# A change to a kernel

A Trainium2 kernel in raw Bass. Each change is traced through the code before it is run; then its result is given, and at the end why.

## The inputs

From the reference program:

~~~python
kernel_name = 'mk_conv_preact_d4_conv_nchw384_r2_eb9fee'
~~~

The reference program's inputs, by name, type and shape:

~~~text
x: float32 [2, 192, 64, 64]
L0_conv_w_qkv: float32 [576, 192]
L0_conv_w_dw3: float32 [576, 1, 3, 3]
L0_conv_w_dw5: float32 [576, 1, 5, 5]
L0_conv_w_dw7: float32 [576, 1, 7, 7]
L0_conv_w_pconv: float32 [576, 1728]
L0_conv_w_proj: float32 [192, 192]
L0_conv_temperature: float32 [8, 1, 1]
L0_conv_attn_scales: float32 [3]
L1_conv_w_qkv: float32 [576, 192]
L2_conv_W_proj: float32 [416, 192]
L2_conv_b_proj: float32 [416]
L2_conv_A_log: float32 [192, 16]
L2_conv_D: float32 [192]
L2_conv_dt_bias: float32 [192]
L2_conv_W_out: float32 [192, 192]
L2_conv_b_out: float32 [192]
L3_conv_w: float32 [192, 1, 7, 7]
L3_conv_b: float32 [192]
~~~

## The kernel

This version passes the check below. Parts that the changes do not touch are left out, as marked.

~~~python
import concourse.bass as bass
from concourse import mybir
from contextlib import ExitStack
F32 = mybir.dt.float32
BF16 = mybir.dt.bfloat16
F16 = mybir.dt.float16
ALU = mybir.AluOpType
ACT = mybir.ActivationFunctionType
AX = mybir.AxisListType.X
B, C, H, W = 2, 192, 64, 64
HW = H * W
HC = C // 2
# ... lines 13 to 17 left out
NT = 3
# ... lines 19 to 26 left out
SHIFTED = [0, 1, 2, 5, 6, 7]
# ... lines 28 to 32 left out
N_STATE = 16
CH = 1024
POOL_STATES = [2, 6, 10, 14]
VECTOR_STATES = [n for n in range(N_STATE) if n not in POOL_STATES]
class Arena:
    def __init__(self, mem, size):
        self.mem, self.size, self.at = mem, size, 0
    def take(self, *dims):
        n = 1
        for d in dims:
            n *= d
        v = self.mem[:, self.at:self.at + n]
        self.at += n
        assert self.at <= self.size, (self.at, self.size)
        if len(dims) == 2:
            v = v.rearrange("p (a b) -> p a b", a=dims[0])
        if len(dims) == 3:
            v = v.rearrange("p (a b c) -> p a b c", a=dims[0], b=dims[1])
        return v
    def take16(self, *dims, dt=BF16):
        n = 1
        for d in dims:
            n *= d
        v = self.mem[:, self.at:self.at + n // 2].bitcast(dt)
        self.at += n // 2
        assert self.at <= self.size
        if len(dims) == 2:
            v = v.rearrange("p (a b) -> p a b", a=dims[0])
        if len(dims) == 3:
            v = v.rearrange("p (a b c) -> p a b c", a=dims[0], b=dims[1])
        return v
# ... lines 64 to 81 left out
def build(nc, inp, out):
    with ExitStack() as ctx:
        SIZE = 53100
        mem = ctx.enter_context(nc.sbuf_tensor("mem", [128, SIZE], F32))
        ps = ctx.enter_context(nc.psum_tensor("ps", [128, 8, 512], F32))
        n_sem = [0]
# ... lines 88 to 93 stand in the diff
        def dram(name, shape):
            return nc.dram_tensor(name, shape, F32).ap()
        base_d = nc.dram_tensor("base_phases", [QKV, TAPROWS, PITCH], F16).ap()
        d_dram = nc.dram_tensor("depthwise_out", [3 * QKV, PHASES, 4 * BLOCKS], F16).ap()
        planes_d = nc.dram_tensor("l3_planes", [B, C, TAPROWS, 2 * PLANE], F16).ap()
        conv_d = dram("l3_conv", [B, C, HW])
        x2 = dram("x_after_1", [B, C, HW])
        xin = inp["x"].rearrange("b c h w -> b c (h w)")
        xout = out.rearrange("b c h w -> b c (h w)")
        ar = Arena(mem, SIZE)
# ... lines 104 to 114 left out
        ar = fresh()
        xt = ar.take(NT, HW)
# ... lines 117 to 121 left out
def group_norm(nc, sem, ar, ps, inp, layer, ident, xt, x_dram=None, dst=None, phased=None, apply=True,
# ... lines 123 to 134 left out
    (loaded, consts, stat_done, chain, averaged, rooted, ready, normed) = sem.norm
    steps = NT * 8 + NT + 1 + 4 + 7
    dst = xt if dst is None else dst
    L = layer
# ... lines 139 to 141 left out
    with nc.Block() as block:
        @block.sync
        def _(sp):
            if x_dram is not None:
                for t in range(NT):
                    for p0, b, c0, n in pieces(t):
                        sp.dma_start(xt[p0:p0 + n, t, :], x_dram[b, c0:c0 + n, :]).then_inc(loaded[t], 16)
            if L == 0:
                sp.dma_start(ident, inp["ident"]).then_inc(consts, 16)
            sp.dma_start(gm, inp["gmat"]).then_inc(consts, 16)
            if more_sp is not None:
                more_sp(sp)
        if more_pool is not None:
            @block.gpsimd
            def _(pool):
                more_pool(pool)
        @block.vector
        def _(dve):
            n = [steps * L]
            def step(ins):
                ins.then_inc(chain, 1)
                n[0] += 1
                dve.wait_ge(chain, n[0])
            for t in range(NT):
                if x_dram is not None:
                    dve.wait_ge(loaded[t], 16 * len(pieces(t)))
                for k in range(8):
                    last = nc.vector.bn_stats(stats[:, t * 8 + k, :], xt[:, t, 512 * k:512 * k + 512])
                    last.then_inc(chain, 1)
                    n[0] += 1
            dve.wait_ge(chain, n[0])
            for t in range(NT):
                ins = nc.vector.bn_aggr(mv[:, t, :], stats[:, t * 8:t * 8 + 8, :].rearrange("p a b -> p (a b)"))
                ins.then_inc(chain, 1)
                n[0] += 1
            dve.wait_ge(chain, n[0])
            step(nc.vector.tensor_tensor(sq[:, :, 0], mv[:, :, 0], mv[:, :, 0], ALU.mult))
# ... lines 179 to 181 left out
            step(nc.vector.tensor_tensor(msq, gst[:, :, 0], gst[:, :, 0], ALU.mult))
            step(nc.vector.tensor_tensor(var, gst[:, :, 1], msq, ALU.subtract))
# ... lines 184 to 187 left out
            step(nc.vector.tensor_tensor(sd, rs, rs, ALU.mult))
            step(nc.vector.tensor_tensor(sd, sd, var, ALU.mult))
            step(nc.vector.tensor_scalar(sd, sd, -0.5, 1.5, ALU.mult, ALU.add))
            step(nc.vector.tensor_tensor(rs, rs, sd, ALU.mult))
            step(nc.vector.tensor_tensor(nb, gst[:, :, 0], rs, ALU.mult))
            step(nc.vector.tensor_scalar(nb, nb, -1.0, None, ALU.mult))
            if phased is not None:
                for t in range(2):
                    for r in range(4):
                        o, x = by_phase(t, r)
                        nc.vector.tensor_scalar(o, x, rs[:, t:t + 1], nb[:, t:t + 1], ALU.mult, ALU.add).then_inc(normed[t], 1)
            elif apply:
                nc.vector.tensor_scalar(dst[:, 0], xt[:, 0], rs[:, 0:1], nb[:, 0:1], ALU.mult, ALU.add).then_inc(normed[0], 1)
                nc.vector.tensor_scalar(dst[:, 1], xt[:, 1], rs[:, 1:2], nb[:, 1:2], ALU.mult, ALU.add).then_inc(normed[1], 1)
        @block.tensor
        def _(pe):
            pe.wait_ge(consts, 16 * (L + 2))
            pe.wait_ge(stat_done, L + 1)
            for t in range(NT):
                last = linear(nc, ps[:, t, 0:2], gm[:, 0:192], gm[:, 192:384], 0, t, mv, 0, 2)
            last.then_inc(averaged, 1)
        @block.scalar
        def _(act):
            act.wait_ge(ready, L + 1)
            nc.scalar.activation(sd, var, ACT.Sqrt).then_inc(rooted, 1)
            act.wait_ge(chain, steps * (L + 1))
            if phased is not None:
                for r in range(4):
                    o, x = by_phase(2, r)
                    nc.scalar.activation(o, x, ACT.Identity, bias=nb[:, 2:3], scale=rs[:, 2:3]).then_inc(normed[2], 1)
            elif apply:
                nc.scalar.activation(dst[:, 2], xt[:, 2], ACT.Identity, bias=nb[:, 2:3],
                                     scale=rs[:, 2:3]).then_inc(normed[2], 1)
    return rs, nb
def layer0_depthwise(nc, sem, ar, ps, inp, xin, ident, base_d, d_dram):
    xn = ar.take(NT, HW)
    at = ar.at
    raw = ar.take(NT, HW)
    group_norm(nc, sem, ar, ps, inp, 0, ident, raw, x_dram=xin, phased=xn)
    ar.at = at
    NM, NSTB, NWIN = 5, 4, 3
    w = ar.take(3, QKV)
    stb = ar.take16(NSTB, 4, PITCH, dt=F16)
    ext = ar.take16(len(SHIFTED), 4, PITCH, dt=F16)
# ... lines 232 to 273 left out
    with nc.Block() as block:
        @block.sync
        def _(sp):
# ... lines 277 to 283 left out
            def store_shifted(m, g):
                if g in SHIFTED:
                    row = 32 + 4 * (g - 5) if g >= 5 else 44 + 4 * g
                    sp.wait_ge(ext_done, shifts_to(m, g))
                    sp.dma_start(base_d[128 * m:128 * m + width(m), row:row + 4, :].rearrange("c r n -> c (r n)"),
                                 ext[0:width(m), SHIFTED.index(g)].rearrange("p r n -> p (r n)")).then_inc(ext_stored[SHIFTED.index(g)], 16)
# ... lines 290 to 372 left out
        def _(act):
            def base(m, g):
                j = 8 * m + g
                for b in range(B):
# ... lines 377 to 380 left out
                    nc.scalar.copy(stb_part(m, g, 0, b), base_psum(m, b).rearrange("p (r n) -> p r n", r=4)).then_inc(base_hi, 1)
            def taps(n):
# ... lines 383 to 385 left out
                nc.scalar.copy(wh[n % 2][0:64 + TAPROWS, 0], w32[n % 2][0:64 + TAPROWS]).then_inc(w_hi, 1)
            def unit(n, k):
# ... lines 388 to 391 left out
                nc.scalar.copy(stg_part(n, k, 0), dw_psum(u)).then_inc(dw_hi, 1)
# ... lines 393 to 404 left out
        def _(pool):
            def shift(m, g):
                if g in SHIFTED:
                    pool.wait_ge(base_lo, 2 * (8 * m + g) + 2)
                    if m:
                        pool.wait_ge(ext_stored[SHIFTED.index(g)], 16 * m)
                    src, dst = grid(stb[0:width(m), (8 * m + g) % NSTB]), grid(ext[0:width(m), SHIFTED.index(g)])
                    if g >= 5:
                        src, dst = src[:, :, :, 0:7], dst[:, :, :, 1:8]
                    else:
                        src, dst = src[:, :, :, 1:8], dst[:, :, :, 0:7]
                    nc.gpsimd.tensor_copy(dst, src).then_inc(ext_done, 1)
            def split_taps(n):
                pool.wait_ge(w_hi, n + 1)
                q = slice(0, 64 + TAPROWS)
                nc.gpsimd.tensor_tensor(wh[n % 2][q, 1], w32[n % 2][q], wh[n % 2][q, 0], ALU.subtract).then_inc(w_lo, 1)
# ... lines 421 to 431 left out
        def _(dve):
            def base(m, g):
                for b in range(B):
                    dve.wait_ge(base_hi, 2 * (8 * m + g) + b + 1)
                    nc.vector.tensor_tensor(stb_part(m, g, 1, b), base_psum(m, b).rearrange("p (r n) -> p r n", r=4),
                                            stb_part(m, g, 0, b), ALU.subtract).then_inc(base_lo, 1)
            def unit(n, k):
                u = UPB * n + k
                dve.wait_ge(dw_hi, u + 1)
                nc.vector.tensor_tensor(stg_part(n, k, 1), dw_psum(u), stg_part(n, k, 0), ALU.subtract).then_inc(dw_lo, 1)
# ... lines 442 to 451 left out
def layer0_pointwise(nc, sem, ar, ps, inp, d_dram, gacc, vall):
# ... lines 453 to 456 left out
    ar.at = at
# ... lines 458 to 470 left out
    with nc.Block() as block:
        @block.sync
        def _(sp):
            sp.dma_start(pw32, inp["pw"]).then_inc(pw_loaded, 16)
            sp.wait_ge(pw_split, 1)
            for j in range(NJ):
                if j >= NSLOT:
                    sp.wait_ge(acc_done, 4 * (j - NSLOT + 1))
                src = d_dram[:, 2 * j:2 * j + 2, :].rearrange("c f n -> c (f n)")
                sp.dma_start(dbuf[:, j % NSLOT, 0:NK - 1], src[0:128 * (NK - 1)].rearrange("(k p) n -> p k n", p=128)
                             ).then_inc(d_loaded[j % NSLOT], 16)
                sp.dma_start(dbuf[0:64, j % NSLOT, NK - 1], src[128 * (NK - 1):3 * QKV]).then_inc(d_loaded[j % NSLOT], 16)
# ... lines 483 to 518 left out
        def _(dve):
            dve.wait_ge(pw_hi, 1)
            nc.vector.tensor_tensor(pw[:, 1], pw32, pw[:, 0], ALU.subtract).then_inc(pw_split, 1)
        @block.scalar
        def _(act):
            act.wait_ge(pw_loaded, 16)
            nc.scalar.copy(pw[:, 0], pw32).then_inc(pw_hi, 1)
            for i in range(NBLK):
                act.wait_ge(acc_done, i + 1)
                if i >= 2:
                    act.wait_ge(gram_sum, i - 1)
                bank = 2 * (i % 2)
                nc.scalar.copy(qkv[:, i % 2, 0:HALF], ps[:, bank, 0:HALF])
                nc.scalar.copy(qkv[:, i % 2, HALF:2 * C], ps[:, bank + 1, 0:2 * C - HALF])
                nc.scalar.copy(vall[:, PHASES * (i % 2) + i // 2, :], ps[:, bank + 1, 2 * C - HALF:HALF]).then_inc(qkv_out, 1)
            act.wait_ge(gram_sum, NBLK)
            for b in range(B):
                nc.scalar.copy(gacc[0:HC, 2 * b:2 * b + 2, 0:2 * HC], ps[0:HC, 4 + 2 * b, 0:4 * HC].rearrange("p (a c) -> p a c", a=2))
                nc.scalar.copy(gacc[0:HC, 2 * b:2 * b + 2, 2 * HC:3 * HC], ps[0:HC, 5 + 2 * b, 0:2 * HC].rearrange("p (a c) -> p a c", a=2))
def layer0_attention(nc, sem, ar, ps, inp, vall, ident, gacc, attn_w, xin, xt):
    x_loaded = sem("l0_x_loaded")
    attention(nc, sem, ar, ps, inp, ident, gacc, attn_w, 0, (xt, xin, x_loaded))
# ... lines 541 to 552 left out
    with nc.Block() as block:
        @block.sync
        def _(sp):
            sp.dma_start(wp[0:HC], inp["wproj0"]).then_inc(wp_loaded, 16)
# ... lines 557 to 585 left out
        def _(act):
            act.wait_ge(m_sum, 1)
            nc.scalar.copy(m0[0:HC], ps[0:HC, 0:BH, 0:C]).then_inc(m_out, 1)
            for i in range(NG):
                act.wait_ge(v_sum, i + 1)
                if i >= 2:
                    act.wait_ge(o_sum, i - 1)
                for h in range(2):
                    k = 2 * (i % 2) + h
                    ins = nc.scalar.copy(vs[0:HC, k, :].rearrange("p (n f) -> p f n", f=4),
                                         ps[0:HC, k, :].rearrange("p (f n) -> p f n", f=4))
                ins.then_inc(v_out, 1)
        @block.vector
        def _(dve):
            dve.wait_ge(x_loaded, 16 * 4)
            for i in range(NG):
                b, r, q, bank = i // 8, i // 2 % 4, i % 2, 4 + 2 * (i % 2)
                lo = 64 * b
                def part(v):
                    return v.rearrange("p (y r x f) -> p y r x f", y=16, r=4, x=8)[:, :, r, :, 4 * q:4 * q + 4]
                def summed(v):
                    return v.rearrange("p (y x f) -> p y x f", y=16, x=8)
                dve.wait_ge(o_sum, i + 1)
                nc.vector.tensor_tensor(part(xt[:, b, :]), summed(ps[:, bank, :]), part(xt[:, b, :]), ALU.add).then_inc(o_add, 1)
                nc.vector.tensor_tensor(part(xt[lo:lo + 64, 2, :]), summed(ps[lo:lo + 64, bank + 1, :]),
                                        part(xt[lo:lo + 64, 2, :]), ALU.add).then_inc(o_add, 1)
def attention(nc, sem, ar, ps, inp, ident, gacc, attn_w, layer, load=None):
# ... lines 613 to 628 left out
    eq = ar.take(BH * HD, HD)
    rank = ar.take(BH, HD)
    em = ar.take(BH, HD)
# ... lines 632 to 645 stand in the diff
    with nc.Block() as block:
        @block.sync
        def _(sp):
            sp.dma_start(bm[P_], inp["head_mask"]).then_inc(consts, 16)
            sp.dma_start(temp[P_], inp["temperature_rows"]).then_inc(consts, 16)
            sp.dma_start(scl[P_], inp["scales_rows"]).then_inc(consts, 16)
            sp.dma_start(tri[P_], inp["tri"]).then_inc(consts, 16)
            if load is not None:
                for t in range(NT):
                    for p0, b, c0, n in pieces(t):
# ... lines 656 to 690 stand in the diff
            step(V.tensor_reduce(a[P_], sc[P_].rearrange("p b (h j) -> p b j h", h=HH), AX, ALU.add))
            step(V.tensor_tensor(a[P_], a[P_], bc(rcp[P_, 0, :].unsqueeze(2), [HC, BH, HD]), ALU.mult))
            if layer == 0:
                step(V.tensor_tensor(a[P_].rearrange("p (b h) j -> p b h j", b=B), a[P_].rearrange("p (b h) j -> p b h j", b=B),
                                     bc(temp[P_].unsqueeze(1).unsqueeze(3), [HC, B, 2, HD]), ALU.mult))
            else:
                step(V.tensor_scalar(a[P_], a[P_], 1.0 / float(HW) ** 0.5, None, ALU.mult))
            step(V.tensor_reduce(mx[P_], a[P_], AX, ALU.max))
            V.tensor_tensor(em[P_], a[P_], bc(mx[P_].unsqueeze(2), [HC, BH, HD]), ALU.subtract).then_inc(centred, 1)
            if layer == 0:
                for b in range(BH):
                    ai = bc(a[P_, b, :].unsqueeze(2), [HC, HD, HD])
                    aj = bc(a[P_, b, :].unsqueeze(1), [HC, HD, HD])
                    cb, eb = cmp[P_, b * HD:(b + 1) * HD, :], eq[P_, b * HD:(b + 1) * HD, :]
                    step(V.tensor_tensor(cb, aj, ai, ALU.is_gt))
                    step(V.tensor_tensor(eb, aj, ai, ALU.is_equal))
# ... lines 707 to 713 stand in the diff
                    step(V.tensor_scalar(em[P_], rank[P_], float(top), None, ALU.is_lt))
                    step(V.tensor_tensor(em[P_], em[P_], e[P_], ALU.mult))
                else:
# ... lines 717 to 719 left out
                if layer == 0:
                    step(V.tensor_scalar(se[P_], se[P_], scl[P_, k:k + 1], None, ALU.mult))
                dst = wsum if k == 0 else em
                step(V.tensor_tensor(dst[P_], em[P_], bc(se[P_].unsqueeze(2), [HC, BH, HD]), ALU.mult))
                if k:
                    step(V.tensor_tensor(wsum[P_], wsum[P_], em[P_], ALU.add))
            for b in range(BH):
                step(V.tensor_tensor(attn_w[P_, b, :].rearrange("p (h j) -> p h j", h=HH),
                                     bc(wsum[P_, b, :].unsqueeze(1), [HC, HH, HD]),
                                     bc(bm[P_].unsqueeze(2), [HC, HH, HD]), ALU.mult))
def residual_block(nc, sem, ps, tag, xt, linear_of, x_from=None, x_to=None, xr=None, bias=None):
# ... lines 731 to 737 left out
        def _(sp):
            n_st = 0
            for i in range(NP):
                t, n0 = i // 2, (i % 2) * 2048
                if x_from is not None:
                    if i >= 2:
                        sp.wait_ge(added, 4 * (i - 1))
                    for p0, b, c0, n in pieces(t):
                        sp.dma_start(xr[p0:p0 + n, i % 2, :], x_from[b, c0:c0 + n, n0:n0 + 2048]).then_inc(loaded[i % 2], 16)
                if x_to is not None:
                    sp.wait_ge(added, 4 * (i + 1))
                    for p0, b, c0, n in pieces(t):
                        sp.dma_start(x_to[b, c0:c0 + n, n0:n0 + 2048], xt[p0:p0 + n, t, n0:n0 + 2048]).then_inc(stored, 16)
                        n_st += 1
            if n_st:
                sp.wait_ge(stored, 16 * n_st)
        @block.tensor
        def _(pe):
            for m in range(NP * 4):
                if m >= 8:
                    pe.wait_ge(added, m - 7)
                linear_of(ps[:, m % 8, :], m // 8, (m % 8) * 512).then_inc(summed, 1)
        @block.vector
        def _(dve):
            need = [0, 0]
            for m in range(NP * 4):
                i = m // 4
                if x_from is not None and m % 4 == 0:
                    need[i % 2] += 16 * len(pieces(i // 2))
                    dve.wait_ge(loaded[i % 2], need[i % 2])
                dve.wait_ge(summed, m + 1)
                o = xt[:, m // 8, (m % 8) * 512:(m % 8) * 512 + 512]
                x = o if x_from is None else xr[:, i % 2, (m % 4) * 512:(m % 4) * 512 + 512]
                if bias is None:
                    ins = nc.vector.tensor_tensor(o, ps[:, m % 8, :], x, ALU.add)
                else:
                    ins = nc.vector.scalar_tensor_tensor(out=o, in0=ps[:, m % 8, :], scalar=bias[:, m // 8:m // 8 + 1],
                                                         in1=x, op0=ALU.add, op1=ALU.add)
                ins.then_inc(added, 1)
def layer1(nc, sem, ar, ps, inp, xt_, x2, ident, gacc, attn_w):
    xn = ar.take(NT, HW)
    at = ar.at
    group_norm(nc, sem, ar, ps, inp, 1, ident, xt_, dst=xn)
    ar.at = at
    SRC = [0, 2, 1]
    NB = HW // 128
# ... lines 784 to 796 left out
    def parts(b):
# ... lines 798 to 800 left out
    with nc.Block() as block:
        @block.sync
        def _(sp):
            sp.dma_start(wqk[:, 0, :], inp["w1qk"][0:128, :]).then_inc(wload, 16)
            sp.dma_start(wqk[0:64, 1, :], inp["w1qk"][128:192, :]).then_inc(wload, 16)
            sp.dma_start(wv[0:HC], inp["w1v"]).then_inc(wload, 16)
        @block.tensor
        def _(pe):
            for k in range(NB + 1):
# ... lines 810 to 815 left out
                if k >= 1:
                    j = k - 1
                    pe.wait_ge(tout, j + 1)
                    for b in range(B):
                        for rb, x0, _, n in parts(b):
# ... lines 821 to 827 left out
            for b in range(B):
                for rb, _, c0, n in parts(b):
# ... lines 830 to 851 left out
        def _(act):
            for k in range(NB):
                act.wait_ge(tsum, k + 1)
                nc.scalar.copy(xt[:, k % 2, :], ps[:, k % 2, 0:2 * C]).then_inc(tout, 1)
            act.wait_ge(xxsum, 1)
            nc.scalar.copy(xx.rearrange("p (b r) c -> p b r c", b=B)[:, :, 0, :],
                           ps[:, 2, 0:2 * C].rearrange("p (b c) -> p b c", b=B)).then_inc(xxout, 1)
            nc.scalar.copy(xx.rearrange("p (b r) c -> p b r c", b=B)[0:64, :, 1, :],
                           ps[0:64, 3, 0:2 * C].rearrange("p (b c) -> p b c", b=B)).then_inc(xxout, 1)
            act.wait_ge(tts, 1)
            nc.scalar.copy(tt.rearrange("p (b r) c -> p b r c", b=B)[:, :, 0, :],
                           ps[:, 4:8, 0:2 * C].rearrange("p (b r) c -> p b r c", b=B)[:, :, 0, :])
            nc.scalar.copy(tt.rearrange("p (b r) c -> p b r c", b=B)[0:64, :, 1, :],
                           ps[0:64, 4:8, 0:2 * C].rearrange("p (b r) c -> p b r c", b=B)[:, :, 1, :]).then_inc(tto, 1)
            act.wait_ge(gsum, 1)
            nc.scalar.copy(gacc[0:HC, :, 0:2 * HC], ps[0:HC, 0:4, 0:2 * HC])
            nc.scalar.copy(gacc[0:HC, :, 2 * HC:3 * HC], ps[0:HC, 4:8, 0:HC])
    ar.at = at + 2 * 2 * C + B * 2 * C + 2 * 2 * C + B * 2 * 2 * C + 2 * C
    attention(nc, sem, ar, ps, inp, ident, gacc, attn_w, 1)
# ... lines 871 to 877 left out
    with nc.Block() as block:
        @block.tensor
        def _(pe):
            for bh in range(BH):
                ins = nc.tensor.transpose(ps[0:HC, 0, bh * HC:(bh + 1) * HC], attn_w[0:HC, bh, :], ident[0:HC, 0:HC])
            ins.then_inc(a_sum, 1)
            pe.wait_ge(a_out, 1)
            for b in range(B):
                for h in range(2):
                    nc.tensor.matmul(ps[:, 1 + b, h * HC:(h + 1) * HC], wv[0:HC, h, 0:128], awt[0:HC, 2 * b + h, :],
                                     start=(h == 0), stop=True, skip_group_check=True)
                    ins = nc.tensor.matmul(ps[64 * b:64 * b + 64, 3 + b, h * HC:(h + 1) * HC], wv[0:HC, h, 128:192],
                                           awt[0:HC, 2 * b + h, :], start=(h == 0), stop=True, skip_group_check=True)
            ins.then_inc(m_sum, 1)
        @block.scalar
        def _(act):
            act.wait_ge(a_sum, 1)
            nc.scalar.copy(awt[0:HC], ps[0:HC, 0, 0:BH * HC].rearrange("p (a c) -> p a c", a=BH)).then_inc(a_out, 1)
            act.wait_ge(m_sum, 1)
            nc.scalar.copy(ma, ps[:, 1:3, 0:C])
            for b in range(B):
                nc.scalar.copy(mc[64 * b:64 * b + 64], ps[64 * b:64 * b + 64, 3 + b, 0:C]).then_inc(m_out, 1)
# ... lines 900 to 913 left out
def layer2(nc, sem, ar, ps, inp, xt, x2, ident):
    xn = xt
    NPR = 2 * C + 64
    y = ar.take(NT, HW)
    woa = ar.take(C)
    woc = ar.take(C)
    cols = ar.take(16)
# ... lines 921 to 928 stand in the diff
    ring_at = ar.at
    zs, dxs = [z, xn[:, 0], xn[:, 1]], [dx, xn[:, 2]]
    ar.at = at
    w16 = [ar.take16(2, NPR, dt=F16) for _ in range(2)]
    x16 = [ar.take16(2 * NT, 512, dt=F16).rearrange("p (s t) n -> p s t n", s=2) for _ in range(2)]
    assert ar.at <= ring_at
    ar.at = ring_at
    stage = ar.take(NT * N_STATE * 128)
    parts = stage.bitcast(BF16).rearrange("p (a n) -> p a n", a=3)
# ... lines 938 to 943 stand in the diff
    sel_loaded = sem("l2_selector_loaded")
    selc = sem("l2_selector_ready")
    def load_weights(sp):
        sp.dma_start(stage[0:96], inp["sel2"]).then_inc(sel_loaded, 16)
        for dst, src in ((wst[:, 0], inp["w2a"]), (wst[:, 1], inp["w2c"]), (woa, inp["wo2a"]), (woc, inp["wo2c"]),
                          (cols[:, 0:15], inp["cols2"]), (na, inp["alog2"]), (bias_s, inp["bcbias2"])):
            sp.dma_start(dst, src).then_inc(loaded, 16)
# ... lines 951 to 955 left out
    group_norm(nc, sem, norm_at, ps, inp, 2, ident, xt, more_sp=load_weights, more_pool=convert_selector)
    WSCALE = 64.0
    NK2 = HW // 512
# ... lines 959 to 961 left out
    w_lo = sem("l2_weights_low_part")
    x_hi = sem("l2_x_high_part")
    x_lo = sem("l2_x_low_part")
# ... lines 965 to 970 stand in the diff
    sp_exp = sem("l2_softplus_exp")
    sp_ln = sem("l2_softplus_log")
    z_done = sem("l2_delta_ready")
    def softplus_half(eng, t, h, func, buf):
        zh = zs[t][:, 2 * CH * h:2 * CH * h + 2 * CH]
# ... lines 976 to 983 left out
    def finish_softplus(dve, t, h, buf):
        dve.wait_ge(sp_ln, 2 * t + h + 1)
        zh = zs[t][:, 2 * CH * h:2 * CH * h + 2 * CH]
        nc.vector.scalar_tensor_tensor(out=zh, in0=zh, scalar=0.0, in1=buf, op0=ALU.max, op1=ALU.add).then_inc(z_done, 1)
# ... lines 988 to 1002 stand in the diff
                if q < 8:
                    return
                k, i = (q - 8) // NOUT, (q - 8) % NOUT
                if i == 0:
                    pe.wait_ge(bc_out, k + 1)
# ... lines 1008 to 1012 left out
            for k in range(NK2):
# ... lines 1014 to 1016 left out
                def by_image(i, c0):
# ... lines 1018 to 1021 left out
                    for n, (a, xa) in enumerate(PASSES):
                        for b in range(B):
                            p = slice(64 * b, 64 * b + 64)
                            ins = nc.tensor.matmul(out[p], w16[a][p, 1, c0:c0 + 64], x[p, xa, 2], start=False, stop=(n == 2))
                    ins.then_inc(summed, 1)
                def two_tiles(i, c0):
# ... lines 1028 to 1030 left out
                    for n, (a, xa) in enumerate(PASSES):
                        for t in range(2):
                            p = slice(64 * t, 64 * t + 64)
# ... lines 1034 to 1051 left out
        def _(act):
            def high(k):
                if k >= 2:
                    act.wait_ge(summed, NOUT * (k - 1))
                nc.scalar.copy(x16[k % 2][:, 0], xn[:, :, 512 * k:512 * k + 512]).then_inc(x_hi, 1)
            def out(k, i, dst, bias):
                act.wait_ge(summed, NOUT * k + i + 1)
                nc.scalar.activation(dst[:, 512 * k:512 * k + 512], ps[:, (NOUT * k + i) % 8, :], ACT.Identity, bias=bias, scale=1.0 / WSCALE
# ... lines 1060 to 1066 left out
            for k in range(NK2):
# ... lines 1068 to 1074 left out
                if k + 2 < NK2:
# ... lines 1076 to 1084 left out
        def _(dve):
            V = nc.vector
            def low(k):
                if k >= 2:
                    dve.wait_ge(summed, NOUT * (k - 1))
                dve.wait_ge(x_hi, k + 1)
                V.tensor_tensor(x16[k % 2][:, 1], xn[:, :, 512 * k:512 * k + 512], x16[k % 2][:, 0], ALU.subtract).then_inc(x_lo, 1)
            def split_bc(k):
# ... lines 1093 to 1107 stand in the diff
            low(0)
            low(1)
            for t in range(NT):
                V.tensor_tensor(cols[:, 5 * t + 1:5 * t + 2], cols[:, 5 * t + 1:5 * t + 2], cols[:, 5 * t + 2:5 * t + 3], ALU.add).then_inc(prep, 1)
            dve.wait_ge(prep, NT + 1)
            V.tensor_scalar(na, na, -1.0, None, ALU.mult).then_inc(prep, 1)
            dve.wait_ge(selc, 1)
            for k in range(NK2):
                split_bc(k)
                if k + 2 < NK2:
                    low(k + 2)
# ... lines 1119 to 1146 stand in the diff
    def count(t, j, n):
        return N * NCH * t + N * j + n
    def vector_count(t, j, n):
        return len(VECTOR_STATES) * (j + NCH * t) + VECTOR_STATES.index(n) + 1
    def pool_count(t, j, n):
        return len(POOL_STATES) * (j + NCH * t) + POOL_STATES.index(n) + 1
    def wait_times_c(eng, t, j, n):
# ... lines 1154 to 1182 stand in the diff
                    pe.wait_ge(yadd, j + (NCH * t + 1))
                for a in range(2):
                    ins = nc.tensor.matmul(py[:, a, :], ident, hh[:, n % 4, 512 * a:512 * a + 512],
                                           start=(n % N == 0), stop=(n % N == N - 1))
                ins.then_inc(ysum, 1)
            def chunk(t, j, first=False):
                b_bcast(t, j, 0)
# ... lines 1190 to 1200 stand in the diff
                with pe.Fori(1 if t == 0 else 0, NCH) as j:
                    chunk(t, j)
            for n in (-2, -1):
                accumulate(NT - 1, NCH, n)
        @block.scalar
        def _(act):
            def keep_state(t, j, n):
                act.wait_ge(scan_done, count(t, j, n) + 3)
                nc.scalar.copy(hs[:, n:n + 1], hh[:, n % 4, CH - 1:CH]).then_inc(carried, 1)
# ... lines 1210 to 1212 left out
            def softplus(t, h, func):
                softplus_half(act, t, h, func, half_of(dxs[t % 2], h))
            def chunk(t, j, first=False, last=False):
                for n in range(N):
                    act.wait_ge(scan_done, count(t, j, n) + 1)
                    act.nop(nofuse=True)
                    decay = pb[n % 2] if n in POOL_STATES else halves(da[:, n % 2, :])
                    nc.scalar.activation(decay, halves(zs[t][:, bass.ds(j * CH, CH)]), ACT.Exp, scale=na[:, t, n:n + 1]
# ... lines 1221 to 1232 stand in the diff
                        if n == 4:
                            softplus(0, 1, ACT.Exp)
                        if n == 6:
# ... lines 1236 to 1251 left out
                keep_state(t, j, N - 1)
            for t in range(NT):
# ... lines 1254 to 1258 left out
                with act.Fori(1, NCH - 1) as j:
                    chunk(t, j)
                chunk(t, NCH - 1, last=True)
        @block.gpsimd
        def _(pool):
            for t in range(NT):
                for j in range(NCH):
                    if j % 2 == 0:
                        pool.wait_ge(dx_done, 2 * t + j // 2 + 1)
# ... lines 1268 to 1282 stand in the diff
                V.tensor_tensor(half_of(dxs[t % 2], h), half_of(zs[t], h), half_of(y[:, t], h), ALU.mult).then_inc(dx_done, 1)
            def product(t, j, n):
                dve.wait_ge(bsum, vector_count(t, j, n))
                V.tensor_tensor(pb[n % 2], pb[n % 2], halves(dxs[t % 2][:, bass.ds(j * CH, CH)]), ALU.mult).then_inc(dbx_done, 1)
            def scan(t, j, n, first):
                m = count(t, j, n)
                if n in POOL_STATES:
                    dve.wait_ge(dbx_pool, pool_count(t, j, n))
                else:
                    dve.wait_ge(dbx_done, vector_count(t, j, n))
                dve.wait_ge(exp_done, m + 1)
                dve.wait_ge(ysum, m + 1)
# ... lines 1295 to 1301 stand in the diff
                dve.wait_ge(yd_done, h)
                V.tensor_tensor(s, py, s, ALU.add).then_inc(yadd, 1)
            def chunk(t, j, first=False, last=False):
                for n in range(N):
# ... lines 1306 to 1308 left out
                    if n == 1 and first and t:
                        add_y(t, 0, halves(y[:, t - 1, HW - CH:HW]), 2 * t)
                    if n == 1 and not first:
                        add_y(t, j, halves(y[:, t, bass.ds((j - 1) * CH, CH)]), 2 * t + 1 + last)
                    if first and t == 0:
                        if n == 12:
                            finish_softplus(dve, 0, 1, half_of(dxs[0], 1))
                        if n == 14:
                            times_x(0, 1)
                    if last and t + 1 < NT:
                        if n in (11, 13):
                            finish_softplus(dve, t + 1, n // 13, half_of(dxs[(t + 1) % 2], n // 13))
# ... lines 1321 to 1323 left out
            for t in range(NT):
# ... lines 1325 to 1327 left out
                with dve.Fori(1, NCH - 1) as j:
                    chunk(t, j)
                chunk(t, NCH - 1, last=True)
            add_y(NT - 1, NCH, halves(y[:, NT - 1, HW - CH:HW]), 2 * NT)
    ar.at = ring_at
# ... lines 1333 to 1337 left out
def layer3(nc, sem, ar, ps, inp, xt, xout, planes_d, conv_d):
# ... lines 1339 to 1342 left out
    pl = ar.take16(2, TAPROWS * 2 * PLANE, dt=F16)
    cv = pl.rearrange("p a n -> p (a n)").bitcast(F32)[:, 0:NT * HW].rearrange("p (t n) -> p t n", t=NT)
    pl = pl.rearrange("p a (c r h n) -> p a c r h n", r=4, h=2, n=PLANE)
    wh = ar.take16(2, NB3 * WC, dt=F16)
    at = ar.at
    win = ar.take16(NW, BP, PITCH, dt=F16)
    end = ar.at
    ar.at = at
    w32 = [ar.take(3 * WC) for _ in range(2)]
    ar.at = max(ar.at, end)
    stg = ar.take(2, 4 * 256)
    tmp = ar.take(HW)
# ... lines 1355 to 1387 left out
    with nc.Block() as block:
        @block.sync
        def _(sp):
            sp.dma_start(bias, inp["b3"]).then_inc(bias_in, 16)
# ... lines 1392 to 1450 left out
        def _(act):
# ... lines 1452 to 1459 left out
            def taps(i):
                act.wait_ge(tap_in[i % 2], 16 * (i // 2 + 1))
                nc.scalar.copy(wh[0:64 + TAPROWS, 0, 3 * WC * i:3 * WC * (i + 1)], w32[i % 2][0:64 + TAPROWS]).then_inc(tap_hi, 1)
# ... lines 1463 to 1469 left out
            for n in range(NB3):
# ... lines 1471 to 1473 left out
                nc.scalar.copy(stg[:, n % 2, :].rearrange("p (t n) -> p t n", t=2), ps[:, bank(n):bank(n) + 2, :]).then_inc(conv_out, 1)
                act.wait_ge(conv_out, n + 1)
                for b in range(B):
                    dst = conv_d[b, CB * n:CB * n + CB].rearrange("(g j) (f n) -> (j f) g n", j=4, f=M3)
                    act.dma_start(dst, stg[:, n % 2, :].rearrange("p (g b n) -> p g b n", g=4, b=B)[:, :, b]).then_inc(conv_stored[n % 2], 16)
        @block.gpsimd
        def _(pool):
            def grid(v):
                return v.rearrange("p c r h (y x) -> p (c r h) y x", x=8)[:, :, 1:17]
            def taps(i):
                pool.wait_ge(tap_hi, i + 1)
                s = slice(3 * WC * i, 3 * WC * (i + 1))
                q = slice(0, 64 + TAPROWS)
                nc.gpsimd.tensor_tensor(wh[q, 1, s], w32[i % 2][q], wh[q, 0, s], ALU.subtract).then_inc(tap_lo, 1)
            for t in range(NT):
                pool.wait_ge(x_lo, 4 * (t + 1))
                pool.wait_ge(x_hi, 4 * (t + 1))
                k = t % 2
                nc.gpsimd.tensor_copy(grid(pl[:, k, 8:11])[:, :, :, 1:8], grid(pl[:, k, 5:8])[:, :, :, 0:7]).then_inc(shifted, 1)
                nc.gpsimd.tensor_copy(grid(pl[:, k, 11:14])[:, :, :, 0:7], grid(pl[:, k, 0:3])[:, :, :, 1:8]).then_inc(shifted, 1)
                taps(t)
            taps(3)
        @block.vector
        def _(dve):
# ... lines 1498 to 1512 left out
            for t in range(NT):
# ... lines 1514 to 1516 left out
                V.tensor_scalar(tmp, xt[:, t], rs[:, t:t + 1], nb[:, t:t + 1], ALU.mult, ALU.add).then_inc(x_norm, 1)
                dve.wait_ge(x_norm, t + 1)
                for r in range(4):
                    dve.wait_ge(x_hi, 4 * t + r + 1)
                    V.tensor_tensor(flat(main_rows(t, r, 1)), natural(tmp, r), flat(main_rows(t, r, 0)), ALU.subtract).then_inc(x_lo, 1)
# ... lines 1522 to 1539 left out
def layouts(v):
# ... lines 1541 to 1586 left out
    sel = np.zeros((3, 32, NT, N_STATE, 128), f)
# ... lines 1588 to 1618 left out
~~~

## The check

Each version is built for the chip and then run in the instruction-level simulator with its race detector on. The run must end, and the outputs must be finite and agree with the reference within bounds. A version can fail by a data race, a semaphore race, a deadlock, NaN or inf, wrong values, a read of memory that it has not written, or a refusal by the build. The simulator fills memory that was never written with NaN and refuses most reads of bytes that still belong to an earlier tile.

## Change 1, to the kernel above

~~~diff
--- before.py
+++ after.py
@@ -88,6 +88,9 @@
         def sem(name):
             n_sem[0] += 1
             return ctx.enter_context(nc.semaphore(f"{name}_{n_sem[0]}"))
+        sem.attention = [sem(n) for n in ("attn_consts", "attn_chain", "attn_square_sums", "attn_roots", "attn_k_diagonal",
+                                          "attn_k_broadcast", "attn_centred", "attn_exp")]
+        sem.attention_steps = [0]
         sem.norm = ([sem("norm_x_loaded") for _ in range(NT)], sem("norm_consts"), sem("norm_moments"),
                     sem("norm_vector_chain"), sem("norm_averaged"), sem("norm_rooted"), sem("norm_var_ready"),
                     [sem("norm_tile_done") for _ in range(NT)])
@@ -632,14 +635,7 @@
     se = ar.take(BH)
     wsum = ar.take(BH, HD)
     ar.at = at
-    consts = sem(f"attn{layer}_consts")
-    chain = sem(f"attn{layer}_chain")
-    sums = sem(f"attn{layer}_square_sums")
-    roots = sem(f"attn{layer}_roots")
-    diag_k = sem(f"attn{layer}_k_diagonal")
-    bcast = sem(f"attn{layer}_k_broadcast")
-    centred = sem(f"attn{layer}_centred")
-    exped = sem(f"attn{layer}_exp")
+    (consts, chain, sums, roots, diag_k, bcast, centred, exped) = sem.attention
     P_ = slice(0, HC)
     def bc(v, shape):
         return v.to_broadcast(shape)
@@ -656,35 +652,35 @@
                         sp.dma_start(load[0][p0:p0 + n, t, :], load[1][b, c0:c0 + n, :]).then_inc(load[2], 16)
         @block.tensor
         def _(pe):
-            pe.wait_ge(diag_k, 1)
+            pe.wait_ge(diag_k, layer + 1)
             nc.tensor.matmul(ps[P_, 0, 0:BH * HC], ones[P_, :], dg[P_].rearrange("p a c -> p (a c)"),
                              start=True, stop=True).then_inc(bcast, 1)
         @block.scalar
         def _(act):
-            act.wait_ge(sums, 1)
+            act.wait_ge(sums, layer + 1)
             nc.scalar.activation(nrm[P_], ssq[P_], ACT.Sqrt).then_inc(roots, 1)
-            act.wait_ge(centred, 1)
+            act.wait_ge(centred, layer + 1)
             nc.scalar.activation(e[P_], em[P_], ACT.Exp).then_inc(exped, 1)
         @block.vector
         def _(dve):
-            n = [0]
+            n = sem.attention_steps
             def step(ins):
                 ins.then_inc(chain, 1)
                 n[0] += 1
                 dve.wait_ge(chain, n[0])
             V = nc.vector
-            dve.wait_ge(consts, 64)
+            dve.wait_ge(consts, 64 * (layer + 1))
             step(V.memset(ones[P_], 1.0))
             idb = bc(ident[P_, 0:HC].unsqueeze(1), [HC, BH, HC])
             for x, lo in ((0, 0), (1, 2 * HC)):
                 step(V.tensor_tensor(tmp[P_], gacc[P_, :, lo:lo + HC], idb, ALU.mult))
                 step(V.tensor_reduce(ssq[P_, x, :], tmp[P_], AX, ALU.add))
             V.tensor_copy(rcp[P_], ssq[P_]).then_inc(sums, 1)
-            dve.wait_ge(roots, 1)
+            dve.wait_ge(roots, layer + 1)
             step(V.tensor_scalar(nrm[P_], nrm[P_], 1e-12, None, ALU.max))
             step(V.reciprocal(rcp[P_], nrm[P_]))
             V.tensor_tensor(dg[P_], idb, bc(rcp[P_, 1, :].unsqueeze(2), [HC, BH, HC]), ALU.mult).then_inc(diag_k, 1)
-            dve.wait_ge(bcast, 1)
+            dve.wait_ge(bcast, layer + 1)
             step(V.tensor_tensor(sc[P_], gacc[P_, :, HC:2 * HC], ps[P_, 0, 0:BH * HC].rearrange("p (a c) -> p a c", a=BH), ALU.mult))
             step(V.tensor_tensor(sc[P_].rearrange("p b (h j) -> p b h j", h=HH), sc[P_].rearrange("p b (h j) -> p b h j", h=HH),
                                  bc(bm[P_].unsqueeze(1).unsqueeze(3), [HC, BH, HH, HD]), ALU.mult))
@@ -707,7 +703,7 @@
                     step(V.tensor_tensor(eb, eb, tri[P_], ALU.mult))
                     step(V.tensor_tensor(cb, cb, eb, ALU.add))
                 step(V.tensor_reduce(rank[P_], cmp[P_].rearrange("p (b i) j -> p b i j", b=BH), AX, ALU.add))
-            dve.wait_ge(exped, 1)
+            dve.wait_ge(exped, layer + 1)
             parts = [HD // 2, HD * 2 // 3, HD * 3 // 4] if layer == 0 else [HD]
             for k, top in enumerate(parts):
                 if layer == 0:
@@ -921,8 +917,9 @@
     na = ar.take(NT, N_STATE)
     sel32 = ar.take(NT * N_STATE * 128 // 2)
     sel = sel32.bitcast(BF16).rearrange("p (a c) -> p a c", a=NT * N_STATE)
-    bc3 = ar.take16(2, HW)
+    b3 = ar.take16(HW)
     hs = ar.take(N_STATE)
+    bc_d = nc.dram_tensor("l2_bc", [B, 2 * N_STATE, HW], F32).ap()
     z = ar.take(HW)
     at = ar.at
     dx = ar.take(HW)
@@ -938,6 +935,7 @@
     wst = ar.take(2, NPR)
     bias_s = ar.take(1)
     full = ar.take(2, 512)
+    rest = ar.take(512)
     tmp0 = ar.take(2 * CH)
     ar.at = at
     loaded = sem("l2_weights")
@@ -965,6 +963,7 @@
     summed = sem("l2_products_in_psum")
     bc_out = sem("l2_bc_out")
     bcv = sem("l2_bc_chain")
+    bc_stored = [sem("l2_bc_stored") for _ in range(2)]
     moved = sem("l2_bc_moved")
     proj_out = sem("l2_products_out")
     sp_abs = sem("l2_softplus_abs")
@@ -988,15 +987,20 @@
     with nc.Block() as block:
         @block.sync
         def _(sp):
-            for h in range(2):
-                s = slice(2 * CH * h, 2 * CH * h + 2 * CH)
-                sp.wait_ge(bcv, 5 * 4 * (h + 1))
-                for part in range(3):
-                    for b in range(B):
-                        for x in range(2):
-                            sp.dma_start(bc3[32 * part + 16 * b:32 * part + 16 * b + 16, x, s],
-                                         parts[64 * b + 16 * x:64 * b + 16 * x + 16, part, s]).then_inc(moved, 16)
-            sp.wait_ge(moved, 16 * 24)
+            for k in range(NK2):
+                sp.wait_ge(bc_out, k + 1)
+                for b in range(B):
+                    sp.dma_start(bc_d[b, :, 512 * k:512 * k + 512], full[64 * b:64 * b + 2 * N_STATE, k % 2]).then_inc(bc_stored[k % 2], 16)
+                if k % 4 == 3:
+                    s = slice(512 * (k - 3), 512 * (k + 1))
+                    sp.wait_ge(bcv, 5 * (k + 1))
+                    for part in range(3):
+                        for b in range(B):
+                            sp.dma_start(b3[32 * part + 16 * b:32 * part + 16 * b + 16, s],
+                                         parts[64 * b:64 * b + 16, part, s]).then_inc(moved, 16)
+            for x in range(2):
+                sp.wait_ge(bc_stored[x], 16 * NK2)
+            sp.wait_ge(moved, 16 * 12)
         @block.tensor
         def _(pe):
             def free(q):
@@ -1093,15 +1097,15 @@
                 s, f, n = slice(512 * k, 512 * k + 512), full[:, k % 2], 5 * k
                 dve.wait_ge(summed, NOUT * k + 1)
                 if k >= 2:
-                    dve.wait_ge(bcv, 5 * (k - 1))
+                    dve.wait_ge(bc_stored[k % 2], 32 * (k // 2))
                 V.tensor_scalar(f, ps[:, NOUT * k % 8, :], 1.0 / WSCALE, bias_s, ALU.mult, ALU.add).then_inc(bc_out, 1)
                 dve.wait_ge(bc_out, k + 1)
                 V.tensor_copy(parts[:, 0, s], f).then_inc(bcv, 1)
                 for part in (1, 2):
                     dve.wait_ge(bcv, n + 2 * part - 1)
-                    V.tensor_tensor(f, f, parts[:, part - 1, s], ALU.subtract).then_inc(bcv, 1)
+                    V.tensor_tensor(rest, f if part == 1 else rest, parts[:, part - 1, s], ALU.subtract).then_inc(bcv, 1)
                     dve.wait_ge(bcv, n + 2 * part)
-                    V.tensor_copy(parts[:, part, s], f).then_inc(bcv, 1)
+                    V.tensor_copy(parts[:, part, s], rest).then_inc(bcv, 1)
             dve.wait_ge(loaded, 112)
             dve.wait_ge(w_hi, 1)
             V.scalar_tensor_tensor(out=w16[1], in0=wst, scalar=WSCALE, in1=w16[0], op0=ALU.mult, op1=ALU.subtract).then_inc(w_lo, 1)
@@ -1119,28 +1123,25 @@
             finish_softplus(dve, 0, 0, tmp0)
     ar.at = ring_at
     da = ar.take(2, CH)
-    dbx = ar.take(CH)
+    dbx = ar.take(2, CH)
     hh = ar.take(4, CH)
-    cs = ar.take(2, CH)
+    cs = ar.take(4, CH)
     dx_done = sem("l2_dx_ready")
     yd_done = sem("l2_skip_ready")
     bsum = sem("l2_b_broadcast")
-    csum = sem("l2_c_broadcast")
+    b_loaded = [sem("l2_pool_b_loaded") for _ in range(2)]
+    c_loaded = [sem("l2_c_loaded") for _ in range(4)]
     exp_done = sem("l2_decay")
     dbx_done = sem("l2_input")
     dbx_pool = sem("l2_input_pool")
-    bsum_pool = sem("l2_pool_b_broadcast")
-    b_copied = sem("l2_pool_b_copied")
     scan_done = sem("l2_scan")
     hc_pool = sem("l2_h_times_c")
-    c_copied = sem("l2_c_copied")
     ysum = sem("l2_y_accumulated")
     carried = sem("l2_state_carried")
     yadd = sem("l2_y_added")
     N = N_STATE
     NCH = HW // CH
     pb = [ps[:, 0:2, :], ps[:, 2:4, :]]
-    pc = ps[:, 4:6, :]
     py = ps[:, 6:8, :]
     def halves(v):
         return v.rearrange("p (a c) -> p a c", a=2)
@@ -1154,29 +1155,36 @@
         eng.wait_ge(hc_pool, count(t, j, n) + N + 1)
     def half_of(v, h):
         return v[:, 2 * CH * h:2 * CH * h + 2 * CH]
+    def pool_slot(n):
+        return POOL_STATES.index(n) % 2
     with nc.Block() as block:
+        @block.sync
+        def _(sp):
+            def spread(dst, row, t, j, done):
+                for h in range(2):
+                    b = t if t < 2 else h
+                    sp.dma_start(dst[64 * h:64 * h + 64], bc_d[b, row, j * CH:j * CH + CH].partition_broadcast(64)).then_inc(done, 16)
+            def load_b(m):
+                t, j, n = m // (N * NCH), m // N % NCH, m % N
+                if pool_count(t, j, n) > 2:
+                    sp.wait_ge(scan_done, m - 8 + 3)
+                spread(dbx[:, pool_slot(n)], n, t, j, b_loaded[pool_slot(n)])
+            load_b(POOL_STATES[0])
+            for m in range(N * NCH * NT):
+                t, j, n = m // (N * NCH), m // N % NCH, m % N
+                if m + 4 < N * NCH * NT and (m + 4) % N in POOL_STATES:
+                    load_b(m + 4)
+                if m >= 4:
+                    sp.wait_ge(hc_pool, m - 4 + N + 1)
+                spread(cs[:, n % 4], N + n, t, j, c_loaded[n % 4])
         @block.tensor
         def _(pe):
             def b_bcast(t, j, n):
                 pe.wait_ge(scan_done, count(t, j, n) + 1)
                 for a in range(2):
-                    ins = nc.tensor.matmul(pb[n % 2][:, a, :], sel[0:96, N * t + n, :], bc3[0:96, 0, bass.ds(j * CH + 512 * a, 512)],
+                    ins = nc.tensor.matmul(pb[n % 2][:, a, :], sel[0:96, N * t + n, :], b3[0:96, bass.ds(j * CH + 512 * a, 512)],
                                            start=True, stop=True)
                 ins.then_inc(bsum, 1)
-            def c_bcast(t, j, n):
-                pe.wait_ge(c_copied, count(t, j, n) + 1)
-                if n - 1 in [q - 2 for q in POOL_STATES]:
-                    pe.wait_ge(b_copied, pool_count(t, j, n + 1))
-                for a in range(2):
-                    ins = nc.tensor.matmul(pc[:, a, :], sel[0:96, N * t + n, :], bc3[0:96, 1, bass.ds(j * CH + 512 * a, 512)],
-                                           start=True, stop=True)
-                ins.then_inc(csum, 1)
-            def pool_b_bcast(t, j, n):
-                pe.wait_ge(c_copied, count(t, j, n))
-                for a in range(2):
-                    ins = nc.tensor.matmul(pc[:, a, :], sel[0:96, N * t + n, :], bc3[0:96, 0, bass.ds(j * CH + 512 * a, 512)],
-                                           start=True, stop=True)
-                ins.then_inc(bsum_pool, 1)
             def accumulate(t, j, n):
                 wait_times_c(pe, t, j, n)
                 if n == 0:
@@ -1190,11 +1198,8 @@
                 for n in range(N):
                     if n + 1 in VECTOR_STATES:
                         b_bcast(t, j, n + 1)
-                    c_bcast(t, j, n)
                     if n >= 2 or not first:
                         accumulate(t, j, n - 2)
-                    if n + 2 in POOL_STATES:
-                        pool_b_bcast(t, j, n + 2)
             for t in range(NT):
                 if t == 0:
                     chunk(0, 0, first=True)
@@ -1221,12 +1226,6 @@
                                          ).then_inc(exp_done, 1)
                     if n >= 1:
                         keep_state(t, j, n - 1)
-                    act.wait_ge(csum, count(t, j, n) + 1)
-                    wait_times_c(act, t, j, n - 2)
-                    nc.scalar.copy(halves(cs[:, n % 2, :]), pc).then_inc(c_copied, 1)
-                    if n + 2 in POOL_STATES:
-                        act.wait_ge(bsum_pool, pool_count(t, j, n + 2))
-                        nc.scalar.copy(halves(dbx), pc).then_inc(b_copied, 1)
                     if first and t == 0:
                         if n == 2:
                             softplus(0, 1, ACT.Abs)
@@ -1268,15 +1267,16 @@
                     for n in range(N):
                         m = count(t, j, n)
                         if n + 2 in POOL_STATES:
-                            pool.wait_ge(b_copied, pool_count(t, j, n + 2))
-                            nc.gpsimd.tensor_tensor(dbx, dbx, dxs[t % 2][:, bass.ds(j * CH, CH)], ALU.mult).then_inc(dbx_pool, 1)
+                            db = dbx[:, pool_slot(n + 2)]
+                            pool.wait_ge(b_loaded[pool_slot(n + 2)], 32 * ((pool_count(t, j, n + 2) + 1) // 2))
+                            nc.gpsimd.tensor_tensor(db, db, dxs[t % 2][:, bass.ds(j * CH, CH)], ALU.mult).then_inc(dbx_pool, 1)
                         pool.wait_ge(carried, m + 3)
-                        pool.wait_ge(c_copied, m + 2)
-                        nc.gpsimd.tensor_tensor(hh[:, n % 4, :], hh[:, n % 4, :], cs[:, n % 2, :], ALU.mult).then_inc(hc_pool, 1)
+                        pool.wait_ge(c_loaded[n % 4], 32 * (m // 4 + 1))
+                        nc.gpsimd.tensor_tensor(hh[:, n % 4, :], hh[:, n % 4, :], cs[:, n % 4, :], ALU.mult).then_inc(hc_pool, 1)
         @block.vector
         def _(dve):
             V = nc.vector
-            for s, k in ((scan_done, 2), (carried, 2), (ysum, 4), (c_copied, 1), (yadd, 1), (hc_pool, N)):
+            for s, k in ((scan_done, 2), (carried, 2), (ysum, 4), (yadd, 1), (hc_pool, N)):
                 dve.sem_inc(s, k)
             def times_x(t, h):
                 dve.wait_ge(z_done, 2 * t + h + 1)
@@ -1295,7 +1295,7 @@
                 if n == 0:
                     dve.wait_ge(carried, m + 2)
                 in_psum = pb[n % 2].rearrange("p a c -> p (a c)")
-                decay, drive = (in_psum, dbx) if n in POOL_STATES else (da[:, n % 2, :], in_psum)
+                decay, drive = (in_psum, dbx[:, pool_slot(n)]) if n in POOL_STATES else (da[:, n % 2, :], in_psum)
                 V.tensor_tensor_scan(hh[:, n % 4, :], decay, drive, 0.0 if first else hs[:, n:n + 1], ALU.mult, ALU.add).then_inc(scan_done, 1)
             def add_y(t, j, s, h):
                 dve.wait_ge(ysum, count(t, j, 0) + 4)
~~~

### Trace

1. Hunks in order.
- `build`: eight attention semaphores are made once, as `sem.attention`, with a shared counter `sem.attention_steps`.
- `attention`: takes those semaphores; waits become `layer + 1`, `64 * (layer + 1)`, and `n` is the shared list.
- `layer2` buffers: `bc3` (2 x HW, 16-bit) becomes `b3` (HW); a DRAM tensor `bc_d` and a 512-word `rest` are new.
- First block: sync stores `full` to `bc_d` and moves only B parts to `b3`; `split_bc` waits on `bc_stored` and uses `rest`.
- Scan block: `dbx` gets 2 slots and `cs` 4; sync fills both by broadcast DMA. `pc` (banks 4-5), `csum`, `c_copied`, `bsum_pool`, `b_copied` go, with PE's two broadcasts and ACT's two copies.
- Pool and the scan index the new slots.

2. Attention counts. Each layer issues four 16-count `consts` DMAs, so layer 0 ends at 64 and layer 1 at 128, matching `64 * (layer + 1)`. `sums`, `roots`, `diag_k`, `bcast`, `centred` and `exped` each rise once per call. Could `chain` be off in layer 1? `n = sem.attention_steps` carries layer 0's final count, and `step` adds one to both `chain` and `n[0]`, whatever the number of steps per layer. The offsets agree.

3. Space. Known words in layer 2: xt 12288, y 12288, woa and woc 384, cols 16, na 48, sel32 3072, b3 2048, hs 16, z 4096, dx 4096, which is 38352. The scan ring is da 2048 + dbx 2048 + hh 4096 + cs 4096 = 12288, total 50640 of 53100. The net growth there is 3072 - 2048 = 1024 words. About 2460 words remain for `ident` and whatever `fresh()` keeps, whose lines are left out; 128 for ident, and even a kept gacc (4 x 288) and attn_w (4 x 96), would fit. The setup ring is stage 6144 + wst 896 + 1 + full 1024 + rest 512 + tmp0 2048 = 10625, smaller. Nothing printed overflows. Semaphores: eight fewer from attention, eight new, four removed, so the count falls.

4. `split_bc`. Can `full[:, k % 2]` be overwritten while it is stored? k=2 waits `bc_stored[0]` >= 32: both DMAs of k=0, and k=2's DMAs cannot have started because they need `bc_out` 3. k=5 waits 64 on slot 1, for k=1 and 3; k=7 waits 96. The removed wait `bcv 5*(k-1)` guarded DVE's own reads of `f`. Those are the copy (n+1) and the first subtraction (n+2), and the same k waits `n + 2 * part` up to n+4, so they are complete. `rest` is next written after waiting 5(k+1)+1, which follows the last copy's n+5. So the write order on `rest` is covered by the chain.

5. Deadlock between sync and DVE in that block? At k=3 sync issues the k=3 stores and then waits `bcv` 20, which DVE reaches after its k=3 without needing a later store. DVE's k=4 and k=5 need stores of k=0 to 3, already issued. At k=7 the wait is 40. `moved` gets 3 x 2 DMAs in two halves, 12 x 16; each `bc_stored` ends at 4 x 2 x 16 = 128 = `16 * NK2`. All exact, and DRAM has landed before the block closes.

6. Rows. Old code took `parts[64 * b + 16 * x ...]`, x=0 for B and 1 for C. `full[64*b:64*b+32]` therefore lands B states in rows 0-15 and C in 16-31 of `bc_d[b]`. Sync reads row `n` for B and `N + n` for C: the same order. The stored `f` now stays whole, since subtractions go to `rest`. For tiles, `b = t if t < 2 else h` gives batch 0, batch 1, then halves 64*b, agreeing with `lo = 64 * b` in layer 0's third tile. The source `partition_broadcast(64)` is a [64, 1024] read against a [64, 1024] slot; the Trainium skill's DMA page allows a source to repeat elements.

7. `cs` slots. c_loaded: N=16 makes n%4 = m%4; use m is the (m//4+1)-th fill, two DMAs each, so `32 * (m // 4 + 1)`: m=0 gives 32, m=5 gives 64, m=191 gives 1536. Overwrite: m>=4 waits `hc_pool` m-4+17; with the initial 16 this means Pool's multiply m-4 is finished. Pool had waited for the full count before that multiply, so no two fills share the semaphore in flight, the hazard that page warns about.

8. `dbx` slots: 2→0, 6→1, 10→0, 14→1. Pool's thresholds: count 1→32, 2→32, 3→64, 48→768. Refill of state 10 (m=10) waits `scan_done` 5; the initial 2 plus scans 0, 1, 2 is 5, so scan 2 has read slot 0. State 2 of the next chunk (m=18) waits 13, scan 10. The scan waits `dbx_pool`, so Pool's in-place product is finished too.

9. Cycle among sync, Pool, DVE? At trip m sync waits scan m-4 (only in `load_b(m+4)`) and hc m-4. Scan m-4 needs its B, issued at trip m-8, and accumulation m-8, thus hc m-8 and C m-8. Pool before hc m-4 may need B for m-2, issued at trip m-6. For m=0 Pool needs state 2, issued first by `load_b(POOL_STATES[0])`. All dependencies point to earlier trips.

10. Lost waits. ACT's removed copies also held `wait_times_c`; does anything lean on it? Exp m writes `da[:, n % 2]` or `pb[n % 2]` after `scan_done` m+1, meaning scan m-2, which is their last reader or comes after it. `keep_state` has its own scan wait, and Pool overwrites `hh` only after `carried` m+3. The scan rewrites `hh[n % 4]` after `ysum` m+1, accumulation m-4. PE's `b_bcast` has its own scan wait and accumulates after `hc_pool`. ACT on pb and PE on the other pb slot use different banks, and banks 4-5 are idle. Each hazard has a remaining wait.

11. Across tiles: Pool reads `dxs[t % 2]` after `dx_done` 2t + j//2 + 1, untouched. The buffer refilled for t+1 was last read in t-1, whose final scans precede. The `sem_inc` list drops only `c_copied`, whose waits are all gone in the printed lines.

12. Weighing: no fault was met. The riskiest new access is the DMA into `dbx` slots, closed by `sp.wait_ge(scan_done, m - 8 + 3)`, and the one into `cs`, closed by `sp.wait_ge(hc_pool, m - 4 + N + 1)`. The residue is the unseen arena overhead. The forecast is that it passes.

Verdict before the run: it passes the check (chance of passing: 85 in 100).

### Result

The version passed the check. It also gave the right result on a Trainium2 chip.

## Why change 1 passed

A near version failed with a semaphore race:

~~~text
SemaphoreRace: DVE (I-15986) waits for semaphore $194 l2_bc_stored_95 >= 32, which can be met by SP (I-15222) (incremented it to 16), SP (I-15223) (incremented it to 32) and also by SP (I-15225) (incremented it to 48), SP (I-15226) (incremented it to 64): on hardware the wait may pass after either.
~~~

From that version to this one:

~~~diff
--- before.py
+++ after.py
@@ -964,5 +964,5 @@
     bc_out = sem("l2_bc_out")
     bcv = sem("l2_bc_chain")
-    bc_stored = sem("l2_bc_stored")
+    bc_stored = [sem("l2_bc_stored") for _ in range(2)]
     moved = sem("l2_bc_moved")
     proj_out = sem("l2_products_out")
@@ -991,5 +991,5 @@
                 sp.wait_ge(bc_out, k + 1)
                 for b in range(B):
-                    sp.dma_start(bc_d[b, :, 512 * k:512 * k + 512], full[64 * b:64 * b + 2 * N_STATE, k % 2]).then_inc(bc_stored, 16)
+                    sp.dma_start(bc_d[b, :, 512 * k:512 * k + 512], full[64 * b:64 * b + 2 * N_STATE, k % 2]).then_inc(bc_stored[k % 2], 16)
                 if k % 4 == 3:
                     s = slice(512 * (k - 3), 512 * (k + 1))
@@ -999,5 +999,6 @@
                             sp.dma_start(b3[32 * part + 16 * b:32 * part + 16 * b + 16, s],
                                          parts[64 * b:64 * b + 16, part, s]).then_inc(moved, 16)
-            sp.wait_ge(bc_stored, 32 * NK2)
+            for x in range(2):
+                sp.wait_ge(bc_stored[x], 16 * NK2)
             sp.wait_ge(moved, 16 * 12)
         @block.tensor
@@ -1097,5 +1098,5 @@
                 dve.wait_ge(summed, NOUT * k + 1)
                 if k >= 2:
-                    dve.wait_ge(bc_stored, 32 * (k - 1))
+                    dve.wait_ge(bc_stored[k % 2], 32 * (k // 2))
                 V.tensor_scalar(f, ps[:, NOUT * k % 8, :], 1.0 / WSCALE, bias_s, ALU.mult, ALU.add).then_inc(bc_out, 1)
                 dve.wait_ge(bc_out, k + 1)
~~~

The easiest place to break is the reuse of `full[:, k % 2]`: DVE overwrites it at k=2 while sync may still be storing it to `bc_d`. The deciding rule is in the Trainium skill's DMA page: two DMAs in flight on one semaphore can fill each other's count, so a wait may pass before the earlier one has landed. The message shows the same rule.

In the near version every store raised one `bc_stored`. Only `sp.wait_ge(bc_out, k + 1)` stands before the k=1 stores, so they can be in flight with those of k=0. DVE's k=2 wait, `32 * (k - 1)` = 32, is the message's `>= 32`. The increments to 16 and 32 are, by issue order, the k=0 stores, and those to 48 and 64 the k=1 stores. Either pair could meet the wait.

Now `then_inc(bc_stored[k % 2], 16)` separates the parities, and DVE waits `32 * (k // 2)` on its own slot: k=2 and k=3 wait 32, k=6 and k=7 wait 96. The next stores on slot 0 need `bc_out` 3, which DVE raises only after that wait. No other DMA in flight can fill the count. The near version on a chip: not run.

The trace in hindsight. The forecast was right. Step 4 decided it: "k=2's DMAs cannot have started because they need `bc_out` 3" makes the wait unambiguous once each parity has its own semaphore. The near version held the k=2 stores back in the same way, but there the k=1 stores raised the same count. Step 7 closes the same hazard for `c_loaded`. The recounts hold: 50640 of 53100 words, 128 per `bc_stored` semaphore, 12 moves, thresholds 1536 and 768. Step 3's arena overhead and step 11's final scans and remaining `c_copied` waits rested partly on left-out lines; the pass settles that the build had room and that no stale wait broke it. Step 12 ranked the `dbx` and `cs` fills as riskiest, while the near failure lay in the `bc_d` stores.

To carry over. When a change double-buffers DMA stores and a compute engine waits for them before reusing a slot, check that no other slot's DMA, ordered neither after the wait nor after the increments it counts, raises the same semaphore; one semaphore per slot, whose next DMA is gated by that wait, makes the count exact.
